# A change to a kernel

A Trainium2 kernel in raw Bass. Each change is traced through the code before it is run; then its result is given, and at the end why.

## The inputs

From the reference program:

~~~python
kernel_name = 'mk_adaln_d2_jaxref_r8_d7e0b1'
~~~

The reference program's inputs, by name, type and shape:

~~~text
L0_attn_x: float32 [1, 2048, 128]
L0_attn_W_q: float32 [128, 128]
L0_attn_W_dkv: float32 [128, 32]
L0_attn_W_uk: float32 [32, 128]
L0_attn_W_uv: float32 [32, 128]
L0_attn_W_o: float32 [128, 128]
L0_attn_ln_gamma: float32 [32]
L0_attn_ln_beta: float32 [32]
L0_ffn_Wr: float32 [8, 128]
L0_ffn_W1: float32 [8, 128, 512]
L0_ffn_W2: float32 [8, 512, 128]
L0_c: float32 [1, 128]
L0_wmod: float32 [128, 768]
L1_attn_Wq: float32 [16, 8, 8]
L1_attn_Wk: float32 [16, 8, 8]
L1_attn_Wv: float32 [16, 8, 8]
L1_attn_Wo: float32 [128, 128]
L1_ffn_gate_w: float32 [8, 128]
L1_ffn_expert_gate: float32 [8, 352, 128]
L1_ffn_expert_up: float32 [8, 352, 128]
L1_ffn_expert_down: float32 [8, 128, 352]
L1_ffn_shared_gate: float32 [352, 128]
L1_ffn_shared_up: float32 [352, 128]
L1_ffn_shared_down: float32 [128, 352]
L1_c: float32 [1, 128]
L1_wmod: float32 [128, 768]
~~~

## The kernel

This version passes the check below. Parts that the changes do not touch are left out, as marked.

~~~python
import numpy as np
import concourse.bass as bass
from concourse import mybir
from concourse.alu_op_type import AluOpType as ALU
from contextlib import ExitStack
F32 = mybir.dt.float32
BF = mybir.dt.bfloat16
U32 = mybir.dt.uint32
I32 = mybir.dt.int32
ACT = mybir.ActivationFunctionType
AX = mybir.AxisListType
P = 128
T = 2048
D = 128
H, HD = 16, 8
TILES = T // P
CH = 512
NC4 = T // CH
TPC = CH // P
# ... lines 20 to 25 stand in the diff
GH = 4
NG = H // GH
SHIFT0 = 96
MXBUF = 3
RTILES1 = 2 * T // P + E8 - 1
SLOTS = RTILES1 + 1
ROWS1 = SLOTS * P
F16 = mybir.dt.float16
C_ID, C_MN, C_MT, C_UP, C_BD, C_I8, C_IT, C_TH, C_IL, C_TK, C_TR, C_RS, C_IH, C_W = 0, 128, 256, 384, 512, 640, 648, 688, 704, 832, 864, 904, 1032, 1072
# ... lines 35 to 52 left out
def schedule():
# ... lines 54 to 71 left out
    while k < len(base) or s < NST or norms:
        b = len(rot) % MXBUF
        if norms and norms[0][0] <= pe or (k == len(base) and s == NST):
            _, kind, x = norms.pop(0)
# ... lines 76 to 133 left out
ORDER, ROT, _ = schedule()
# ... lines 135 to 137 left out
class Count:
    def __init__(self, sem):
        self.sem, self.value = sem, 0
# ... lines 141 to 143 left out
def open_first(nc, m, dram):
    with ExitStack() as ctx:
        sb = lambda n, s, d=F32: ctx.enter_context(nc.sbuf_tensor(n, s, d))
        free_q, free_k = (t[1][:].bitcast(F32).rearrange("p j t -> p (j t)") for t in (m.QS, m.KS))
        xn, hT = free_q[:, 0:T].rearrange("p (b d) -> p b d", d=D), free_q[:, T:2 * T]
# ... lines 149 to 156 left out
        ln = LayerNorm(nc, ctx, m, 0, xn)
        parts, bank = m.parts, m.bank
# ... lines 159 to 163 left out
        silu_done, bc_done, cols_ready, rows_ready, rows_out = (m.sem(n) for n in ("silu_done", "bc_done", "cols_ready", "rows_ready", "rows_out"))
        gates, modc_ready, weights_ready = Count(m.sem("gates_chain")), Count(m.sem("modc_ready")), m.sem("weights_ready")
# ... lines 166 to 181 left out
        with nc.Block() as block:
            @block.sync
            def _(sp):
# ... lines 185 to 211 left out
            def _(pe):
                def turn(c):
                    if c >= 2:
                        pe.wait_ge(ht_ready, c - 1)
                    ln.wait_chunk(pe, c)
                    for t4 in range(TPC):
                        mm = pe.transpose(bank[1 + c % 2][:, t4 * P:(t4 + 1) * P], xn[:, c * TPC + t4], m.consts[:, C_ID:C_ID + P])
                    mm.then_inc(turned, 1)
# ... lines 220 to 284 left out
            def _(act):
# ... lines 286 to 298 left out
                def split(n):
                    hi(n)
                    if n:
                        mid(n - 1)
# ... lines 303 to 322 left out
                for c in range(NC4):
                    act.wait_ge(latT_turned, c + 1)
                    act.activation(latT[:, cols(c)], bank[1 + c % 2][0:LAT], ACT.Identity, bias=m.lngb[:, 1:2],
                                   scale=m.lngb[:, 0:1]).then_inc(latT_ready, 1)
# ... lines 327 to 452 left out
class LayerNorm:
    def __init__(self, nc, ctx, m, n, xn):
        self.xn, self.taken = xn, 0
        self.roots = (0, NC4, NC4 + 1, 2 * NC4 + 1)[n]
        sb = lambda name, s: ctx.enter_context(nc.sbuf_tensor(f"{name}_ln{n}", s, F32))
        self.m, self.base = m, n * NC4
        self.st, self.mv = sb("st", [P, TILES, 6]), sb("mv", [P, TILES, 2])
        self.a, self.root, self.y, self.t, self.shift = (sb(k, [P, TILES]) for k in "a root y t shift".split())
        self.chain, self.var_ready, self.root_done, self.xn_ready = m.ln_chain, m.sem("ln_var"), m.sem("ln_root"), m.sem("ln_xn")
        self.shift_ready, self.shifts = m.sem("ln_shift"), n // 2 * NC4
# ... lines 463 to 495 left out
def open_second(nc, m, dram):
    with ExitStack() as ctx:
        sb = lambda name, s, d=F32: ctx.enter_context(nc.sbuf_tensor(f"{name}_pj1", s, d))
        hT, xn, got = sb("hT", [P, T]), sb("xn", [P, TILES, D]), sb("got", [P, TILES, 2, D])
        res = [sb(f"res{i}", [P, CH]) for i in range(2)]
        ln = LayerNorm(nc, ctx, m, 2, xn)
        parts, bank = m.parts, m.bank
# ... lines 503 to 505 left out
        turned, ht_ready, v_ready, v_out, proj_ready, hi_done, r_done, mid_done, lo_done = (m.sem("pj1_" + k) for k in names)
        product = lambda n: bank[4 + n % 4]
        cols = lambda c: slice(c * CH, (c + 1) * CH)
        with nc.Block() as block:
            @block.sync
            def _(sp):
                load_rows(sp, m, 0, dram, got)
                clear_shift(sp, m, dram, 0, m.sem("first_in0"))
                for c in range(2):
                    for i in range(2):
                        sp.wait_ge(lo_done, 2 * c + i + 1)
                        store(sp, m, 1, dram, i, cols(c), m.sem(f"stored{c}"))
                    if c == 0:
                        sp.wait_ge(m.sem("stored0"), 16 * 3)
                        load_q(sp, m, 1, dram, 0, cols(0), m.sem("first_in0"))
                        load_k(sp, m, 1, dram, 0, cols(0), m.sem("first_in0"))
                for i in range(2):
                    sp.wait_ge(lo_done, NS - 1 + i)
                    store(sp, m, 1, dram, i, slice(T // 2, T), m.sem("stored2"))
            @block.tensor
            def _(pe):
                def turn(c):
                    ln.wait_chunk(pe, c)
                    if c >= 2:
                        pe.wait_ge(ht_ready, c - 1)
                    for t4 in range(TPC):
                        mm = pe.transpose(bank[c % 2][:, t4 * P:(t4 + 1) * P], xn[:, c * TPC + t4], m.consts[:, C_ID:C_ID + P])
                    mm.then_inc(turned, 1)
# ... lines 534 to 615 left out
            def _(g):
                for n, (i, c) in enumerate(steps):
                    g.wait_ge(mid_done, n + 1)
                    g.tensor_tensor(parts[i][:, 2, cols(c)], res[n % 2][:], parts[i][:, 1, cols(c)], ALU.subtract).then_inc(lo_done, 1)
# ... lines 620 to 623 left out
def store(sp, m, L, dram, i, cols, done):
    dst = bass.AP(dram[f"{('q_parts', 'k_parts')[i]}{L}"].tensor, cols.start, [[T, P], [P * T, 3], [1, cols.stop - cols.start]])
    sp.dma_start(dst, m.parts[i][:, :, cols]).then_inc(done, 16)
# ... lines 627 to 673 left out
def attention(nc, m, L, dram, weight_loads, ln):
    with ExitStack() as ctx:
        sb = lambda name, s, d=F32: ctx.enter_context(nc.sbuf_tensor(f"{name}_at{L}", s, d))
# ... lines 677 to 704 left out
        with nc.Block() as block:
            @block.sync
            def _(sp):
# ... lines 708 to 726 left out
            def _(g):
# ... lines 728 to 752 left out
            def _(pe):
# ... lines 754 to 826 left out
                for item in ORDER:
# ... lines 828 to 831 left out
                    else:
                        _, s, half = item
# ... lines 834 to 838 left out
            def _(act):
# ... lines 840 to 844 left out
                for s, (g, Q, kb) in enumerate(STEPS):
                    off = step_off(s)
                    act.wait_ge(av_done, SB + s + 1)
                    for half in range(2):
                        act.wait_ge(st_ready[half], SB + s + 1)
                        act.activation(probs[:, s % 2, 2 * half:2 * half + 2, off:CH], st[half][:, :, off:CH], ACT.Exp,
                                       scale=SCALE).then_inc(exp_done[half], 1)
# ... lines 852 to 855 left out
            def _(v):
                if L == 0:
                    v.sem_inc(mx_free, MXBUF)
                for k, (kind, x) in enumerate(ROT):
# ... lines 860 to 879 left out
                    elif kind == "turn":
                        if x >= 4:
                            v.wait_ge(shift_set[x % 4], 16 * (L * (NU // 4) + x // 4))
                        v.tensor_copy(shrow[:, x % 4, :], buf[:].bitcast(BF)[0:2 * GH, 0:CH]).then_inc(shift_row, 1)
# ... lines 884 to 887 left out
                    elif kind == "out":
                        xs = m.x[:, x * TPC:(x + 1) * TPC].rearrange("p b d -> p (b d)")
                        v.tensor_tensor(xs, xs, buf[:], ALU.add).then_inc(mx_free, 1)
                        v.wait_ge(mx_free, RB + k + 1 + MXBUF)
                        ln.stats(v, x)
                    else:
                        g, Q = UNITS[x]
                        sums = buf[:].rearrange("p (q j c) -> p q j c", j=GH, c=32)
                        v.reciprocal(rec[:, x % 2], sums[:, :, :, HD]).then_inc(rec_ready, 1)
# ... lines 897 to 903 stand in the diff
        S3 = [P, TILES, E8]
        eq, cand, sel2 = (sb(k, S3) for k in "eq cand sel2".split())
        m1, m2, ix, sm, dif, ex = (sb(k, [P, TILES]) for k in "m1 m2 ix sm dif ex".split())
        both, run, based, rank = sb("both", [P, E8, TILES]), sb("run", [P, E8, TILES]), sb("based", [P, E8, TILES]), sb("rank", S3)
        shifted = sb("shifted", S3)
        ohs, ranked = sb("ohs", [P, 2, TILES, E8]), sb("ranked", [P, 2, TILES, E8])
        oh1, oh2 = ohs[:, 0], ohs[:, 1]
        slot, hi, lo = (sb(k, [P, 2 * TILES]) for k in "slot hi lo".split())
# ... lines 912 to 916 left out
        reach, zero8, ones = sb("reach", [P, 40]), sb("zero8", [P, P]), sb("ones", [P, P])
        xn = m.rows[:]
        ln.xn = xn
        lo_ready, hi_ready, found_ready = (m.sem("rt_" + n) for n in "lo hi found".split())
        grid = sb("grid", [P, 40, E8])
        turned, ht_ready, logits_ready, counted = (m.sem("rt_" + n) for n in "turned ht logits counted".split())
        both_ready, exp_in, exp_out, token_ready = (m.sem("rt_" + n) for n in "both exp_in exp_out token".split())
# ... lines 924 to 931 left out
        with nc.Block() as block:
            @block.sync
            def _(sp):
                for c in range(NC4):
                    ln.wait_chunk(sp, c)
                    sp.dma_start(dram[f"table{L}"].rearrange("(b p) d -> p b d", p=P)[:, c * TPC:(c + 1) * TPC],
                                 m.rows[:, c * TPC:(c + 1) * TPC]).then_inc(m.sem("rt_stored"), 16)
            @block.tensor
            def _(pe):
                def turn(c):
                    ln.wait_chunk(pe, c)
                    for t4 in range(TPC):
                        mm = pe.transpose(m.bank[c][:, t4 * P:(t4 + 1) * P], xn[:, c * TPC + t4], C[:, C_ID:C_ID + P])
                    mm.then_inc(turned, 1)
                turn(0)
                for c in range(NC4):
                    if c + 1 < NC4:
                        turn(c + 1)
                    pe.wait_ge(ht_ready, s4 + c + 1)
                    for b in range(c * TPC, (c + 1) * TPC):
                        mm = pe.matmul(m.bank[4][:, b * E8:(b + 1) * E8], hT[:, b * P:(b + 1) * P], m.wr[L], start=True, stop=True)
                mm.then_inc(logits_ready, 1)
                if shared:
                    shared.products(pe, 0, 2)
# ... lines 956 to 977 stand in the diff
                for c in range(NC4):
                    act.wait_ge(turned, s4 + c + 1)
                    act.activation(hT[:, c * CH:(c + 1) * CH], m.bank[c][:], ACT.Identity, bias=m.modc[:, 4 * L + 2:4 * L + 3],
                                   scale=m.modc[:, 4 * L + 3:4 * L + 4]).then_inc(ht_ready, 1)
                act.wait_ge(exp_in, L + 1)
                if L == 0:
                    act.activation(ex[:], dif[:], ACT.Exp).then_inc(exp_out, 1)
                else:
                    act.activation(f2(shifted[:]), f2(shifted[:]), ACT.Exp)
# ... lines 987 to 992 stand in the diff
                for c in range(NC4):
                    ln.normalise(v, c)
                v.memset(ones[:], 1.).then_inc(both_ready, 1)
                v.memset(zero8[:], 0.).then_inc(k.sem, 1)
                v.tensor_copy(m.iota[:], C[:, C_IL:C_IL + P]).then_inc(k.sem, 1)
                own = lambda n=1: v.wait_ge(k.sem, k.next(n))
                own(2)
                v.wait_ge(logits_ready, L + 1)
                for src, top, oh in ((val, m1, oh1), (sel2[:], m2, oh2)):
                    v.tensor_reduce(top[:], src, AX.X, ALU.max).then_inc(k.sem, 1)
# ... lines 1003 to 1005 left out
                    v.tensor_tensor(cand[:], eq[:], iota, ALU.mult).then_inc(k.sem, 1)
                    own()
                    v.tensor_reduce(ix[:], cand[:], AX.X, ALU.min).then_inc(k.sem, 1)
# ... lines 1009 to 1011 left out
                    if top is m1:
                        v.scalar_tensor_tensor(sel2[:], oh1, NEG, val, ALU.mult, ALU.add).then_inc(k.sem, 1)
# ... lines 1014 to 1024 left out
                if L == 1:
# ... lines 1026 to 1035 left out
                    v.scalar_tensor_tensor(based[:], base[:].unsqueeze(2).to_broadcast([P, E8, TILES]), float(P), run[:], ALU.mult, ALU.add).then_inc(k.sem, 1)
                    own()
                    total = based
                v.tensor_tensor(rank[:], total[:].rearrange("p e b -> p b e"), counts[:, 0:P].rearrange("p (e b) -> p b e", b=TILES), ALU.add).then_inc(k.sem, 1)
                own()
                v.tensor_tensor(ranked[:].rearrange("p i b e -> p i (b e)"), ohs[:].rearrange("p i b e -> p i (b e)"),
                                f2(rank[:]).unsqueeze(1).to_broadcast([P, 2, P]), ALU.mult).then_inc(k.sem, 1)
                own()
                v.tensor_reduce(slot[:], ranked[:].rearrange("p i b e -> p (i b) e"), AX.X, ALU.add).then_inc(k.sem, 1)
# ... lines 1045 to 1050 left out
                own()
                v.tensor_tensor(hi[:], slot[:], lo[:], ALU.subtract).then_inc(k.sem, 1)
                own()
                S32 = [P, 2 * TILES, SLOTS]
                v.tensor_tensor(is_hi[:], C[:, C_IH:C_IH + SLOTS].unsqueeze(1).to_broadcast(S32), hi[:].unsqueeze(2).to_broadcast(S32),
                                ALU.is_equal).then_inc(hi_ready, 1)
                for t in range(2 * TILES):
# ... lines 1058 to 1063 stand in the diff
                v.scalar_tensor_tensor(empty[:], found[0], 0., C[:, C_TR:C_TR + SLOTS], ALU.is_equal, ALU.mult).then_inc(k.sem, 1)
                own(2)
                v.scalar_tensor_tensor(row[:], found[0], 2., second[:], ALU.mult, ALU.add).then_inc(k.sem, 1)
                own()
                v.scalar_tensor_tensor(m.dest[:], row[:], -2., empty[:], ALU.add, ALU.add).then_inc(m.sem("rt_dest"), 1)
                v.wait_ge(exp_out, L + 1)
                if L == 0:
                    v.tensor_scalar(sm[:], ex[:], 1., None, ALU.add).then_inc(k.sem, 1)
                    own()
                else:
                    v.tensor_reduce(sm[:], shifted[:], AX.X, ALU.add).then_inc(k.sem, 1)
                    own()
                    v.tensor_scalar(sm[:], sm[:], 1e-20, 1., ALU.mult, ALU.add).then_inc(k.sem, 1)
                    own()
                    v.tensor_tensor(sm[:], sm[:], ex[:], ALU.add).then_inc(k.sem, 1)
                    own()
                    v.tensor_tensor(grid[:], C[:, C_IT:C_IT + 40].unsqueeze(2).to_broadcast([P, 40, E8]),
                                    texp[:].unsqueeze(1).to_broadcast([P, 40, E8]), ALU.is_ge).then_inc(k.sem, 1)
# ... lines 1082 to 1105 stand in the diff
    g.indirect_dma_start(out=dram[f"eo{L}"], out_offset=bass.IndirectOffsetOnAxis(ap=m.dest[:, n:n + 1], axis=0),
                         in_=rows, in_offset=None).then_inc(done, 16)
class SharedExpert:
    BANKS = (7, 6, 0, 2)
    def __init__(self, m, gw, uw, dw):
        self.m, self.gw, self.uw, self.dw = m, gw, uw, dw
        free = [q[:].bitcast(F32).rearrange("p j t -> p (j t)") for q in (m.QS[0], m.QS[1], m.KS[0])]
        place = lambda k: free[k // 8][:, k % 8 * CH:(k % 8 + 1) * CH]
        self.hid, self.up = [place(2 * n) for n in range(3 * NC4)], [place(2 * n + 1) for n in range(3 * NC4)]
        (self.gu_ready, self.act_out, self.hid_ready, self.down_ready, self.x_done, self.folded) = (
            m.sem("sh_" + n) for n in "gu act_out hid down x folded".split())
    def products(self, pe, first, last):
        m, S = self.m, E8
        for n in range(first, last):
            c, f = divmod(n, 3)
            o, w = BLOCKS1[f]
            if n >= 2:
                pe.wait_ge(self.act_out, 2 * (n - 1))
            for z, wt in enumerate((self.gw, self.uw)):
                mm = pe.matmul(m.bank[2 * (n % 2) + z][0:w], wt[:, S, o:o + w], m.hT[:, c * CH:(c + 1) * CH], start=True, stop=True)
            mm.then_inc(self.gu_ready, 1)
    def down(self, pe, c):
# ... lines 1128 to 1133 stand in the diff
            for f, (o, w) in enumerate(BLOCKS1):
                mm = pe.matmul(m.bank[self.BANKS[c]][:, t4 * P:(t4 + 1) * P], self.hid[3 * c + f][0:w, t4 * P:(t4 + 1) * P],
                               self.dw[0:w, S, f], start=f == 0, stop=f == 2)
        mm.then_inc(self.down_ready, 1)
    def on_act(self, act):
        for n in range(3 * NC4):
            w = BLOCKS1[n % 3][1]
            act.wait_ge(self.gu_ready, n + 1)
            act.activation(self.hid[n][0:w], self.m.bank[2 * (n % 2)][0:w], ACT.Silu).then_inc(self.act_out, 1)
            act.copy(self.up[n][0:w], self.m.bank[2 * (n % 2) + 1][0:w]).then_inc(self.act_out, 1)
# ... lines 1144 to 1357 stand in the diff
        added, written = m.sem("cb_added"), m.sem("cb_written")
        with nc.Block() as block:
            @block.vector
            def _(v):
                for c in range(NC4):
                    add_rows(v, m, 1, c, got)
            @block.scalar
            def _(act):
                for c in range(NC4):
                    scale_rows(act, m, 1, c, got)
            @block.sync
            def _(sp):
                load_rows(sp, m, 1, dram, got)
                for c in range(NC4):
                    sp.wait_ge(added, (TPC + 1) * (NC4 + c + 1))
                    sp.dma_start(out[0].rearrange("(b p) d -> p b d", p=P)[:, c * TPC:(c + 1) * TPC], m.x[:, c * TPC:(c + 1) * TPC]).then_inc(written, 16)
                sp.wait_ge(written, 16 * NC4)
class Memory:
    def __init__(self, nc, ctx):
        sb = lambda n, s, d=F32: ctx.enter_context(nc.sbuf_tensor(n, s, d))
        self.sems = {}
        self.new_sem = lambda n: ctx.enter_context(nc.semaphore(n))
        self.x, self.vall = sb("x", [P, TILES, D]), sb("vall", [P, TILES, D])
# ... lines 1381 to 1390 left out
        self.consts, self.wq, self.wdkv = at["consts"], at["wq0"], at["wdkv"]
# ... lines 1392 to 1396 left out
        self.modc, self.gates = sb("modc", [P, 8]), sb("gates", [P, 4, D])
        self.iota = sb("iota", [P, P], F16)
        self.token, self.dest, self.share = sb("token", [P, SLOTS], U32), sb("dest", [P, SLOTS], U32), sb("share", [P, 2, TILES])
        self.tile_expert = sb("tile_expert", [P, 40], I32)
        self.st = [ctx.enter_context(nc.psum_tensor(f"st{i}", [P, 2, CH], F32)) for i in range(2)]
        self.mxb = [ctx.enter_context(nc.psum_tensor(f"mx{i}", [P, CH], F32)) for i in range(MXBUF)]
        self.avb = ctx.enter_context(nc.psum_tensor("av", [P, CH], F32))
        self.bank = [self.st[0][:, 0], self.st[0][:, 1], self.st[1][:, 0], self.st[1][:, 1]] + [b[:] for b in self.mxb] + [self.avb[:]]
        self.ln_chain, self.pj_chain, self.rt_chain = (Count(self.sem(n)) for n in ("ln_chain", "pj_chain", "rt_chain"))
        self.weights_total = 0
    def sem(self, name):
        if name not in self.sems:
            self.sems[name] = self.new_sem(name)
        return self.sems[name]
def adaln_two_layers(nc, *aps):
    dram = dict(zip(INPUTS, aps))
    out = aps[-1]
    for L in range(2):
# ... lines 1415 to 1417 left out
        dram[f"eo{L}"] = nc.dram_tensor(f"eo{L}", [2 * T + (0, ROWS1)[L], D], F32).ap()
    with ExitStack() as ctx:
        m = Memory(nc, ctx)
        open_first(nc, m, dram)
        for L in range(2):
            if L:
                open_second(nc, m, dram)
            with ExitStack() as wctx:
                if L == 0:
                    w1 = m.weights[:, 0:E8 * FF0].rearrange("p (e f) -> p e f", f=FF0)
                    w2 = m.weights[:, E8 * FF0:2 * E8 * FF0].rearrange("p (k d) -> p k d", d=D)
                    weight_loads = [(w1[:, e], dram["w1"][e]) for e in range(E8)] + [
                        (w2[:, 4 * e:4 * e + 4], dram["w2"][e].rearrange("(k p) d -> p k d", p=P)) for e in range(E8)]
                else:
                    n1 = (E8 + 1) * FF1
                    gw, uw = (m.weights[:, i * n1:(i + 1) * n1].rearrange("p (e f) -> p e f", f=FF1) for i in range(2))
                    dw = m.weights[:, 2 * n1:2 * n1 + (E8 + 1) * 3 * D].rearrange("p (e k d) -> p e k d", k=3, d=D)
                    weight_loads = [(dst[:, 3 * z:3 * z + 3], dram[key][:, 3 * z:3 * z + 3])
                                    for z in range(3) for dst, key in ((gw, "gw"), (uw, "uw"), (dw, "dw"))]
                m.weights_total += len(weight_loads)
                ln = LayerNorm(nc, wctx, m, 2 * L + 1, None)
# ... lines 1439 to 1451 stand in the diff
    a = {k: np.asarray(v) for k, v in i.items()}
    q = np.arange(P)
    consts = np.zeros((P, C_W), np.float32)
    consts[:, C_ID:C_ID + P] = np.eye(P)
    consts[:, C_MN:C_MN + P] = np.where(q[None, :] <= q[:, None], 0, NEG)
    consts[:, C_MT:C_MT + P] = np.where(q[:, None] <= q[None, :], 0, NEG)
    consts[:, C_UP:C_UP + P] = np.where(q[:, None] < q[None, :], 0, -1)
    consts[:, C_RS:C_RS + P] = q[None, :] % TILES > 0
# ... lines 1460 to 1465 left out
    consts[:, C_TK:C_TK + 2 * TILES] = np.tile(P * np.arange(TILES), 2)[None, :] + q[:, None] + 1
# ... lines 1467 to 1473 left out
    dw = np.zeros((E8 + 1, 3 * P, D), np.float32)
    dw[:E8, :FF1] = a["L1_ffn_expert_down"].transpose(0, 2, 1)
    dw[E8, :FF1] = a["L1_ffn_shared_down"].T
    both = lambda e, s: np.concatenate([a[e], a[s][None]]).transpose(2, 0, 1)
# ... lines 1478 to 1490 left out
def kernel(**inputs):
# ... lines 1492 to 1496 left out
    for name in INPUTS:
        a = np.ascontiguousarray(laid[name])
        arrays[f"in_{name}_dram"] = a
        args.append(nc.dram_tensor(f"in_{name}_dram", a.shape, mybir.dt.from_np(a.dtype), kind="ExternalInput").ap())
    args.append(nc.dram_tensor("out_0_dram", (1, T, D), F32, kind="ExternalOutput").ap())
# ... lines 1502 to 1504 left out
~~~

## The check

Each version is built for the chip and then run in the instruction-level simulator with its race detector on. The run must end, and the outputs must be finite and agree with the reference within bounds. A version can fail by a data race, a semaphore race, a deadlock, NaN or inf, wrong values, a read of memory that it has not written, or a refusal by the build. The simulator fills memory that was never written with NaN and refuses most reads of bytes that still belong to an earlier tile.

## Change 1, to the kernel above

~~~diff
--- before.py
+++ after.py
@@ -20,6 +20,8 @@
 LAT = 32
 E8 = 8
 FF0, FF1 = 512, 352
+FB0, FB1 = FF0 // P, 3
+TAKEN1 = 12
 EPS = 1e-5
 NEG = -1e30
 SCALE = float(1 / np.sqrt(np.float32(HD)))
@@ -897,7 +899,7 @@
                         v.wait_ge(rec_ready, UB + x + 1)
                         v.tensor_tensor(att[:, TPC * Q:TPC * Q + TPC, GH * g:GH * g + GH], sums[:, :, :, 0:HD],
                                         rec[:, x % 2].unsqueeze(3).to_broadcast([P, TPC, GH, HD]), ALU.mult).then_inc(mx_free, 1)
-def route(nc, m, L, dram, ln, shared=None):
+def route(nc, m, L, dram, ln, experts, shared=None):
     with ExitStack() as ctx:
         sb = lambda name, s, d=F32: ctx.enter_context(nc.sbuf_tensor(f"{name}_rt{L}", s, d))
         hT = m.hT
@@ -956,22 +958,27 @@
                 pe.wait_ge(both_ready, 2 * L + 2)
                 pe.matmul(counts[:, 0:P], C[:, C_UP:C_UP + P], f2(both[:]), start=True, stop=True)
                 pe.matmul(counts[:, P:2 * P], ones[:], f2(both[:]), start=True, stop=True).then_inc(counted, 1)
-                if shared:
-                    shared.products(pe, 2, 7)
-                pe.wait_ge(hi_ready, L + 1)
-                for t8 in range(4):
-                    if shared:
-                        shared.products(pe, 7 + t8, 8 + t8)
+                def inverse(t8):
                     pe.wait_ge(lo_ready, L * 4 + t8 + 1)
                     for t in range(8 * t8, 8 * t8 + 8):
                         mm = pe.matmul(found[0], told[:, t], is_hi[:, t], start=t == 0, stop=t == 2 * TILES - 1, skip_group_check=True)
                         if t >= TILES:
                             mm = pe.matmul(found[1], told[:, t], is_hi[:, t], start=t == TILES, stop=t == 2 * TILES - 1, skip_group_check=True)
-                mm.then_inc(found_ready, 1)
+                    return mm
                 if shared:
-                    shared.products(pe, 11, 12)
+                    shared.products(pe, 2, 6)
+                pe.wait_ge(hi_ready, L + 1)
+                inverse(0)
+                if shared:
+                    shared.products(pe, 6, 7)
+                inverse(1)
+                inverse(2)
+                inverse(3).then_inc(found_ready, 1)
+                if shared:
+                    shared.products(pe, 7, 12)
                     for c in range(NC4):
                         shared.down(pe, c)
+                experts.on_tensor(pe)
             @block.scalar
             def _(act):
                 ln.take_root(act)
@@ -987,6 +994,7 @@
                     act.activation(ex[:], dif[:], ACT.Exp).then_inc(exp_out, 1)
                 if shared:
                     shared.on_act(act)
+                experts.on_act(act)
             @block.vector
             def _(v):
                 ln.invert(v)
@@ -1058,6 +1066,8 @@
                     ins = v.tensor_scalar(told[:, t], m.iota[:], lo[:, t:t + 1], C[:, C_TK + t:C_TK + t + 1], ALU.is_equal, ALU.mult)
                     if t % 8 == 7:
                         ins.then_inc(lo_ready, 1)
+                if shared:
+                    shared.hidden(v, 0, 6)
                 v.wait_ge(found_ready, L + 1)
                 v.tensor_scalar(m.token[:], found[0], -1., 0., ALU.add, ALU.max).then_inc(token_ready, 1)
                 v.tensor_scalar(second[:], found[1], 0., None, ALU.is_gt).then_inc(k.sem, 1)
@@ -1082,24 +1092,24 @@
                     own()
                     v.tensor_reduce(reach[:], grid[:], AX.X, ALU.add).then_inc(k.sem, 1)
                     own()
-                    v.tensor_scalar(m.tile_expert[:], reach[:], float(E8 - 1), None, ALU.min).then_inc(k.sem, 1)
-                    own()
+                    v.tensor_scalar(m.tile_expert[:], reach[:], float(E8 - 1), None, ALU.min).then_inc(m.sem("rt_experts"), 1)
                 v.reciprocal(m.share[:, 0], sm[:]).then_inc(k.sem, 1)
                 own()
                 v.tensor_tensor(m.share[:, 1], ex[:], m.share[:, 0], ALU.mult).then_inc(k.sem, 1)
                 own()
                 if shared:
-                    shared.on_vector(v)
+                    shared.hidden(v, 6, 3 * NC4)
+                    shared.add(v)
+                experts.on_vector(v)
             @block.gpsimd
             def _(g):
                 if shared:
                     shared.on_pool(g)
                 g.wait_ge(m.sem("rt_stored"), 16 * NC4 * (L + 1))
                 g.wait_ge(token_ready, L + 1)
-                for n in range(TPC):
-                    take(g, m, L, dram, n)
+                experts.on_pool(g)
 def take(g, m, L, dram, n):
-    e, t4 = (n % 4, 0) if L else (n // TPC % 4, n % TPC)
+    e, t4 = (n % TAKEN1, 0) if L else (n // TPC % 4, n % TPC)
     g.indirect_dma_start(out=m.got[e][:, t4], out_offset=None, in_=dram[f"table{L}"],
                          in_offset=bass.IndirectOffsetOnAxis(ap=m.token[:, n:n + 1], axis=0)).then_inc(m.sem(f"f{L}_taken{e}"), 16)
 def put(g, m, L, dram, n, rows, done):
@@ -1128,6 +1138,8 @@
         m, S = self.m, E8
         pe.wait_ge(self.folded, 1)
         pe.wait_ge(self.hid_ready, 3 * c + 3)
+        if c == 0:
+            pe.wait_ge(m.sem("rt_dest"), 2)
         if c >= 2:
             pe.wait_ge(self.act_out, 2 * (9 + c))
         for t4 in range(TPC):
@@ -1144,214 +1156,198 @@
     def on_pool(self, g):
         down = self.dw[:, E8]
         g.tensor_tensor(down, down, self.m.gates[:, 3:4, :].to_broadcast([P, 3, D]), ALU.mult).then_inc(self.folded, 1)
-    def on_vector(self, v):
-        for n in range(3 * NC4):
+    def hidden(self, v, first, last):
+        for n in range(first, last):
             w = BLOCKS1[n % 3][1]
             v.wait_ge(self.act_out, 2 * n + 2)
             v.tensor_tensor(self.hid[n][0:w], self.hid[n][0:w], self.up[n][0:w], ALU.mult).then_inc(self.hid_ready, 1)
+    def add(self, v):
         for c in range(NC4):
             v.wait_ge(self.down_ready, c + 1)
             xs = self.m.x[:, c * TPC:(c + 1) * TPC].rearrange("p b d -> p (b d)")
             v.tensor_tensor(xs, xs, self.m.bank[self.BANKS[c]], ALU.add).then_inc(self.x_done, 1)
             v.wait_ge(self.x_done, c + 1)
-def experts0(nc, m, dram, w1, w2):
-    with ExitStack() as ctx:
-        sb = lambda name, s, d=F32: ctx.enter_context(nc.sbuf_tensor(f"{name}_f0", s, d))
-        rows = m.got
-        hT = [sb(f"hTf{i}", [P, CH]) for i in range(2)]
-        hid = [sb(f"hid{i}", [P, TPC, CH]) for i in range(2)]
-        eo = [sb(f"eo{i}", [P, TPC, D]) for i in range(4)]
-        taken, stored = [m.sem(f"f0_taken{i}") for i in range(4)], [m.sem(f"f0_stored{i}") for i in range(4)]
-        turned, ht_ready, up_ready, hid_ready, down_ready, eo_ready = (m.sem("f0_" + n) for n in "turned ht up hid down eo".split())
-        FB = FF0 // P
-        bank = m.bank
-        with nc.Block() as block:
-            @block.gpsimd
-            def _(g):
-                def take_expert(e):
-                    if e >= 4:
-                        g.wait_ge(turned, e - 3)
-                    for t4 in range(TPC):
-                        take(g, m, 0, dram, e * TPC + t4)
-                for e in range(1, 4):
-                    take_expert(e)
-                g.wait_ge(m.sem("rt_dest"), 1)
-                for e in range(E8):
-                    for t4 in range(TPC):
-                        g.wait_ge(eo_ready, e * TPC + t4 + 1)
-                        put(g, m, 0, dram, e * TPC + t4, eo[e % 4][:, t4], stored[e % 4])
-                    if e + 4 < E8:
-                        take_expert(e + 4)
-                for i in range(4):
-                    g.wait_ge(stored[i], 16 * TPC * E8 // 4)
-            @block.tensor
-            def _(pe):
-                def turn(e):
-                    pe.wait_ge(taken[e % 4], 16 * TPC * (e // 4 + 1))
-                    for t4 in range(TPC):
-                        mm = pe.transpose(bank[e % 2][:, t4 * P:(t4 + 1) * P], rows[e % 4][:, t4], m.consts[:, C_ID:C_ID + P])
-                    mm.then_inc(turned, 1)
-                turn(0)
-                for e in range(E8):
-                    pe.wait_ge(ht_ready, e + 1)
-                    for f in range(FB):
-                        if e:
-                            pe.wait_ge(hid_ready, (e - 1) * FB + f + 1)
-                        pe.matmul(bank[2 + f][:], w1[:, e, f * P:(f + 1) * P], hT[e % 2][:], start=True, stop=True).then_inc(up_ready, 1)
-                    if e + 1 < E8:
-                        turn(e + 1)
-                    if e >= 2:
-                        pe.wait_ge(eo_ready, (e - 1) * TPC)
-                    for t4 in range(TPC):
-                        for f in range(FB):
-                            if t4 == 0:
-                                pe.wait_ge(hid_ready, e * FB + f + 1)
-                            mm = pe.matmul(bank[6 + e % 2][:, t4 * P:(t4 + 1) * P], hid[e % 2][:, f, t4 * P:(t4 + 1) * P], w2[:, e * FB + f],
-                                           start=f == 0, stop=f == FB - 1)
-                    mm.then_inc(down_ready, 1)
-            @block.scalar
-            def _(act):
-                def modulate(e):
-                    act.wait_ge(turned, e + 1)
-                    act.activation(hT[e % 2][:], bank[e % 2][:], ACT.Identity, bias=m.modc[:, 2:3], scale=m.modc[:, 3:4]).then_inc(ht_ready, 1)
-                modulate(0)
-                for e in range(E8):
-                    for f in range(FB):
-                        if e >= 2 and f == 0:
-                            act.wait_ge(down_ready, e - 1)
-                        act.wait_ge(up_ready, e * FB + f + 1)
-                        act.activation(hid[e % 2][:, f], bank[2 + f][:], ACT.Gelu).then_inc(hid_ready, 1)
-                    if e + 1 < E8:
-                        modulate(e + 1)
-            @block.vector
-            def _(v):
-                for e in range(E8):
-                    if e >= 4:
-                        v.wait_ge(stored[e % 4], 16 * TPC * (e // 4))
-                    v.wait_ge(down_ready, e + 1)
-                    for t4 in range(TPC):
-                        v.tensor_tensor(eo[e % 4][:, t4], bank[6 + e % 2][:, t4 * P:(t4 + 1) * P], m.gates[:, 1], ALU.mult).then_inc(eo_ready, 1)
+class Experts0:
+    def __init__(self, nc, ctx, m, dram, w1, w2):
+        sb = lambda n, s, d=F32: ctx.enter_context(nc.sbuf_tensor(f"{n}_f0", s, d))
+        self.m, self.dram, self.w1, self.w2, self.rows = m, dram, w1, w2, m.got
+        self.hT = [m.vall[:, 4 * i:4 * i + 4].rearrange("p b d -> p (b d)") for i in range(2)]
+        self.hid = [sb(f"hid{i}", [P, TPC, CH]) for i in range(2)]
+        self.eo = [m.hT[:, i * CH:(i + 1) * CH].rearrange("p (b d) -> p b d", d=D) for i in range(4)]
+        self.taken, self.stored = [m.sem(f"f0_taken{i}") for i in range(4)], [m.sem(f"f0_stored{i}") for i in range(4)]
+        (self.turned, self.ht_ready, self.up_ready, self.hid_ready, self.down_ready, self.eo_ready) = (
+            m.sem("f0_" + n) for n in "turned ht up hid down eo".split())
+    def on_pool(self, g):
+        def take_expert(e):
+            if e >= 4:
+                g.wait_ge(self.turned, e - 3)
+            for t4 in range(TPC):
+                take(g, self.m, 0, self.dram, e * TPC + t4)
+        for e in range(4):
+            take_expert(e)
+        g.wait_ge(self.m.sem("rt_dest"), 1)
+        for e in range(E8):
+            for t4 in range(TPC):
+                g.wait_ge(self.eo_ready, e * TPC + t4 + 1)
+                put(g, self.m, 0, self.dram, e * TPC + t4, self.eo[e % 4][:, t4], self.stored[e % 4])
+            if e + 4 < E8:
+                take_expert(e + 4)
+        for i in range(4):
+            g.wait_ge(self.stored[i], 16 * TPC * E8 // 4)
+    def on_tensor(self, pe):
+        m, bank, rows, hT, hid = self.m, self.m.bank, self.rows, self.hT, self.hid
+        def turn(e):
+            pe.wait_ge(self.taken[e % 4], 16 * TPC * (e // 4 + 1))
+            for t4 in range(TPC):
+                mm = pe.transpose(bank[e % 2][:, t4 * P:(t4 + 1) * P], rows[e % 4][:, t4], m.consts[:, C_ID:C_ID + P])
+            mm.then_inc(self.turned, 1)
+        turn(0)
+        for e in range(E8):
+            pe.wait_ge(self.ht_ready, e + 1)
+            for f in range(FB0):
+                if e:
+                    pe.wait_ge(self.hid_ready, (e - 1) * FB0 + f + 1)
+                pe.matmul(bank[2 + f][:], self.w1[:, e, f * P:(f + 1) * P], hT[e % 2][:], start=True, stop=True).then_inc(self.up_ready, 1)
+            if e + 1 < E8:
+                turn(e + 1)
+            if e >= 2:
+                pe.wait_ge(self.eo_ready, (e - 1) * TPC)
+            elif e == 0:
+                pe.wait_ge(m.sem("rt_dest"), 1)
+            for t4 in range(TPC):
+                for f in range(FB0):
+                    if t4 == 0:
+                        pe.wait_ge(self.hid_ready, e * FB0 + f + 1)
+                    mm = pe.matmul(bank[6 + e % 2][:, t4 * P:(t4 + 1) * P], hid[e % 2][:, f, t4 * P:(t4 + 1) * P], self.w2[:, e * FB0 + f],
+                                   start=f == 0, stop=f == FB0 - 1)
+            mm.then_inc(self.down_ready, 1)
+    def on_act(self, act):
+        m, bank, hT, hid = self.m, self.m.bank, self.hT, self.hid
+        def modulate(e):
+            act.wait_ge(self.turned, e + 1)
+            act.activation(hT[e % 2][:], bank[e % 2][:], ACT.Identity, bias=m.modc[:, 2:3], scale=m.modc[:, 3:4]).then_inc(self.ht_ready, 1)
+        modulate(0)
+        for e in range(E8):
+            for f in range(FB0):
+                if e >= 2 and f == 0:
+                    act.wait_ge(self.down_ready, e - 1)
+                act.wait_ge(self.up_ready, e * FB0 + f + 1)
+                act.activation(hid[e % 2][:, f], bank[2 + f][:], ACT.Gelu).then_inc(self.hid_ready, 1)
+            if e + 1 < E8:
+                modulate(e + 1)
+    def on_vector(self, v):
+        for e in range(E8):
+            if e >= 4:
+                v.wait_ge(self.stored[e % 4], 16 * TPC * (e // 4))
+            v.wait_ge(self.down_ready, e + 1)
+            for t4 in range(TPC):
+                v.tensor_tensor(self.eo[e % 4][:, t4], self.m.bank[6 + e % 2][:, t4 * P:(t4 + 1) * P], self.m.gates[:, 1],
+                                ALU.mult).then_inc(self.eo_ready, 1)
 BLOCKS1 = [(0, P), (P, P), (2 * P, FF1 - 2 * P)]
-def experts1(nc, m, dram, gw, uw, dw):
-    with ExitStack() as ctx:
-        sb = lambda name, s, d=F32: ctx.enter_context(nc.sbuf_tensor(f"{name}_f1", s, d))
-        rows = [r[:, 0] for r in m.got]
-        hT = [sb(f"hTt{i}", [P, P]) for i in range(2)]
-        sg = [sb(f"sg{i}", [P, FF1]) for i in range(2)]
-        hid = [sb(f"hid{i}", [P, FF1]) for i in range(2)]
-        hidT = [sb(f"hidT{i}", [P, 3, P]) for i in range(2)]
-        eo = [sb(f"eo{i}", [P, D]) for i in range(4)]
-        taken, stored = [m.sem(f"f1_taken{i}") for i in range(4)], [m.sem(f"f1_stored{i}") for i in range(4)]
-        (turned, ht_ready, gu_ready, silu_done, hid_ready, hid_turned, hidT_ready, down_ready, eo_ready) = (
+class Experts1:
+    def __init__(self, nc, ctx, m, dram, gw, uw, dw):
+        sb = lambda n, s, d=F32: ctx.enter_context(nc.sbuf_tensor(f"{n}_f1", s, d))
+        self.m, self.dram, self.gw, self.uw, self.dw, self.rows = m, dram, gw, uw, dw, [r[:, 0] for r in m.got]
+        self.hT, self.sg, self.hid = ([sb(f"{k}{i}", [P, w]) for i in range(2)] for k, w in (("hTt", P), ("sg", FF1), ("hidt", FF1)))
+        self.hidT = [sb(f"hidT{i}", [P, FB1, P]) for i in range(2)]
+        self.eo = [sb(f"eo{i}", [P, D]) for i in range(4)]
+        self.taken, self.stored = [m.sem(f"f1_taken{i}") for i in range(TAKEN1)], [m.sem(f"f1_stored{i}") for i in range(4)]
+        (self.turned, self.ht_ready, self.gu_ready, self.silu_done, self.hid_ready, self.hid_turned, self.hidT_ready, self.down_ready, self.eo_ready) = (
             m.sem("f1_" + n) for n in "turned ht gu silu hid hid_turned hidT down eo".split())
-        G, U, X, O = m.bank[0:2], m.bank[2:4], m.bank[4:6], m.bank[6:8]
-        N, ident = RTILES1, m.consts[:, C_ID:C_ID + P]
-        Q4 = ROWS1 // P // 4
-        with nc.Block() as block:
-            @block.gpsimd
-            def _(g):
-                g.wait_ge(m.sem("rt_dest"), 2)
-                for n in range(4, N + 7):
-                    if n < N:
-                        g.wait_ge(turned, n - 3)
-                        take(g, m, 1, dram, n)
-                    if n >= 7:
-                        g.wait_ge(eo_ready, n - 6)
-                        put(g, m, 1, dram, n - 7, eo[(n - 7) % 4][:], stored[(n - 7) % 4])
-                for z in range(4):
-                    g.wait_ge(stored[z], 16 * len(range(z, N, 4)))
-            @block.tensor
-            def _(pe):
-                expert = lambda n: pe.value_load(m.tile_expert[0:1, bass.ds(n, 1)], min_val=0, max_val=E8 - 1)
-                def turn(z, q):
-                    pe.wait_ge(taken[z], 16 * (q + 1))
-                    pe.transpose(X[z % 2][:, 0:P], rows[z], ident).then_inc(turned, 1)
-                def gate_up(n, z):
-                    e = expert(n)
-                    pe.wait_ge(ht_ready, n + 1)
-                    pe.matmul(G[z % 2][:, 0:FF1], hT[z % 2][:], gw[:, bass.ds(e, 1), :], start=True, stop=True)
-                    pe.matmul(U[z % 2][:, 0:FF1], hT[z % 2][:], uw[:, bass.ds(e, 1), :], start=True, stop=True).then_inc(gu_ready, 1)
-                def turn_hidden(n, z, later=True):
-                    if later:
-                        pe.wait_ge(ht_ready, n + 3)
-                    pe.wait_ge(hid_ready, n + 1)
-                    for f, (o, w) in enumerate(BLOCKS1):
-                        mm = pe.transpose(X[z % 2][0:w, (f + 1) * P:(f + 2) * P], hid[z % 2][:, o:o + w], ident)
-                    mm.then_inc(hid_turned, 1)
-                def down(n, z, reused=True):
-                    e = expert(n)
-                    if reused:
-                        pe.wait_ge(eo_ready, n - 1)
-                    pe.wait_ge(hidT_ready, n + 1)
-                    for f, (o, w) in enumerate(BLOCKS1):
-                        mm = pe.matmul(O[z % 2][:, 0:P], hidT[z % 2][0:w, f], dw[0:w, bass.ds(e, 1), f], start=f == 0, stop=f == 2)
-                    mm.then_inc(down_ready, 1)
-                turn(0, 0)
-                turn(1, 0)
-                gate_up(0, 0)
-                for n in range(1, 5):
-                    turn((n + 1) % 4, (n + 1) // 4)
-                    gate_up(n, n % 4)
-                    turn_hidden(n - 1, (n - 1) % 4)
-                    if n >= 2:
-                        down(n - 2, (n - 2) % 4, n >= 4)
-                with pe.Fori(1, Q4 - 1) as i:
-                    for z in range(1, 5):
-                        turn((z + 1) % 4, i + (z + 1) // 4)
-                        gate_up(4 * i + z, z % 4)
-                        turn_hidden(4 * i + z - 1, (z - 1) % 4)
-                        down(4 * i + z - 2, (z - 2) % 4)
-                for n in range(4 * Q4 - 3, N):
-                    if n + 1 < N:
-                        turn((n + 1) % 4, (n + 1) // 4)
-                    gate_up(n, n % 4)
-                    turn_hidden(n - 1, (n - 1) % 4, n + 1 < N)
-                    down(n - 2, (n - 2) % 4)
-                turn_hidden(N - 1, (N - 1) % 4, False)
-                down(N - 2, (N - 2) % 4)
-                down(N - 1, (N - 1) % 4)
-            @block.scalar
-            def _(act):
-                def modulate(n, z):
-                    act.wait_ge(turned, n + 1)
-                    act.activation(hT[z % 2][:], X[z % 2][:, 0:P], ACT.Identity, bias=m.modc[:, 6:7], scale=m.modc[:, 7:8]).then_inc(ht_ready, 1)
-                def silu(n, z, reused=True):
-                    if reused:
-                        act.wait_ge(hid_ready, n - 1)
-                    act.wait_ge(gu_ready, n + 1)
-                    act.activation(sg[z % 2][:], G[z % 2][:, 0:FF1], ACT.Silu).then_inc(silu_done, 1)
-                modulate(0, 0)
-                for n in range(4):
-                    modulate(n + 1, n + 1)
-                    silu(n, n, n >= 2)
-                with act.Fori(1, Q4 - 1) as i:
-                    for z in range(4):
-                        modulate(4 * i + z + 1, z + 1)
-                        silu(4 * i + z, z)
-                for n in range(4 * Q4 - 4, N):
-                    if n + 1 < N:
-                        modulate(n + 1, n + 1)
-                    silu(n, n)
-            @block.vector
-            def _(v):
-                def hidden(n):
-                    v.wait_ge(silu_done, n + 1)
-                    v.tensor_tensor(hid[n % 2][:], U[n % 2][:, 0:FF1], sg[n % 2][:], ALU.mult).then_inc(hid_ready, 1)
-                def hidden_turned(n):
-                    v.wait_ge(hid_turned, n + 1)
-                    v.tensor_copy(hidT[n % 2][:], X[n % 2][:, P:4 * P].rearrange("p (f t) -> p f t", t=P)).then_inc(hidT_ready, 1)
-                def finish(n):
-                    if n >= 4:
-                        v.wait_ge(stored[n % 4], 16 * (n // 4))
-                    v.wait_ge(down_ready, n + 1)
-                    v.tensor_tensor(eo[n % 4][:], O[n % 2][:, 0:P], m.gates[:, 3], ALU.mult).then_inc(eo_ready, 1)
-                for n in range(N + 2):
-                    if n < N:
-                        hidden(n)
-                    if 1 <= n <= N:
-                        hidden_turned(n - 1)
-                    if n >= 2:
-                        finish(n - 2)
+        self.G, self.U, self.X, self.O = m.bank[0:2], m.bank[2:4], m.bank[4:6], m.bank[6:8]
+    def on_pool(self, g):
+        def store(n):
+            g.wait_ge(self.eo_ready, n + 1)
+            put(g, self.m, 1, self.dram, n, self.eo[n % 4][:], self.stored[n % 4])
+        for n in range(TAKEN1):
+            take(g, self.m, 1, self.dram, n)
+        g.wait_ge(self.m.sem("rt_dest"), 2)
+        for n in range(RTILES1):
+            if n + TAKEN1 < RTILES1:
+                g.wait_ge(self.turned, n + 1)
+                take(g, self.m, 1, self.dram, n + TAKEN1)
+            store(n)
+        for z in range(4):
+            g.wait_ge(self.stored[z], 16 * len(range(z, RTILES1, 4)))
+    def on_tensor(self, pe):
+        m, ident = self.m, self.m.consts[:, C_ID:C_ID + P]
+        def turn(n):
+            pe.wait_ge(self.taken[n % TAKEN1], 16 * (n // TAKEN1 + 1))
+            if n >= 2:
+                pe.wait_ge(self.ht_ready, n - 1)
+            pe.transpose(self.X[n % 2][:, 0:P], self.rows[n % TAKEN1], ident).then_inc(self.turned, 1)
+        def gate_up(n, e):
+            if n < 2:
+                pe.wait_ge(m.sem("sh_x"), NC4)
+            else:
+                pe.wait_ge(self.hid_ready, n - 1)
+            pe.wait_ge(self.ht_ready, n + 1)
+            for bank, wt in ((self.G, self.gw), (self.U, self.uw)):
+                mm = pe.matmul(bank[n % 2][:, 0:FF1], self.hT[n % 2][:], wt[:, bass.ds(e, 1), 0:FF1], start=True, stop=True)
+            mm.then_inc(self.gu_ready, 1)
+        def turn_hidden(n):
+            if n >= 2:
+                pe.wait_ge(self.hidT_ready, n - 1)
+            if n + 2 < RTILES1:
+                pe.wait_ge(self.ht_ready, n + 3)
+            pe.wait_ge(self.hid_ready, n + 1)
+            for f, (o, w) in enumerate(BLOCKS1):
+                mm = pe.transpose(self.X[n % 2][0:w, (f + 1) * P:(f + 2) * P], self.hid[n % 2][:, o:o + w], ident)
+            mm.then_inc(self.hid_turned, 1)
+        def down(n, e):
+            if n >= 2:
+                pe.wait_ge(self.eo_ready, n - 1)
+            pe.wait_ge(self.hidT_ready, n + 1)
+            for f, (o, w) in enumerate(BLOCKS1):
+                mm = pe.matmul(self.O[n % 2][:, 0:P], self.hidT[n % 2][0:w, f], self.dw[0:w, bass.ds(e, 1), f], start=f == 0, stop=f == FB1 - 1)
+            mm.then_inc(self.down_ready, 1)
+        turn(0)
+        pe.wait_ge(m.sem("rt_experts"), 1)
+        expert = []
+        for n in range(RTILES1 + 2):
+            if n + 1 < RTILES1:
+                turn(n + 1)
+            if n < RTILES1:
+                expert.append(pe.value_load(m.tile_expert[0:1, n:n + 1], min_val=0, max_val=E8 - 1))
+                gate_up(n, expert[n])
+            if 1 <= n <= RTILES1:
+                turn_hidden(n - 1)
+            if n >= 2:
+                down(n - 2, expert[n - 2])
+    def on_act(self, act):
+        m = self.m
+        def modulate(n):
+            act.wait_ge(self.turned, n + 1)
+            if n >= 2:
+                act.wait_ge(self.gu_ready, n - 1)
+            act.activation(self.hT[n % 2][:], self.X[n % 2][:, 0:P], ACT.Identity, bias=m.modc[:, 6:7], scale=m.modc[:, 7:8]).then_inc(self.ht_ready, 1)
+        modulate(0)
+        for n in range(RTILES1):
+            if n + 1 < RTILES1:
+                modulate(n + 1)
+            if n >= 2:
+                act.wait_ge(self.hid_ready, n - 1)
+            act.wait_ge(self.gu_ready, n + 1)
+            act.activation(self.sg[n % 2][:], self.G[n % 2][:, 0:FF1], ACT.Silu).then_inc(self.silu_done, 1)
+    def on_vector(self, v):
+        for n in range(RTILES1 + 2):
+            if n < RTILES1:
+                if n >= 2:
+                    v.wait_ge(self.hid_turned, n - 1)
+                v.wait_ge(self.silu_done, n + 1)
+                v.tensor_tensor(self.hid[n % 2][:], self.U[n % 2][:, 0:FF1], self.sg[n % 2][:], ALU.mult).then_inc(self.hid_ready, 1)
+            if 1 <= n <= RTILES1:
+                k = n - 1
+                if k >= 2:
+                    v.wait_ge(self.down_ready, k - 1)
+                v.wait_ge(self.hid_turned, k + 1)
+                v.tensor_copy(self.hidT[k % 2][:], self.X[k % 2][:, P:4 * P].rearrange("p (f t) -> p f t", t=P)).then_inc(self.hidT_ready, 1)
+            if n >= 2:
+                k = n - 2
+                if k >= 4:
+                    v.wait_ge(self.stored[k % 4], 16 * (k // 4))
+                v.wait_ge(self.down_ready, k + 1)
+                v.tensor_tensor(self.eo[k % 4][:], self.O[k % 2][:, 0:P], self.m.gates[:, 3], ALU.mult).then_inc(self.eo_ready, 1)
 def combine(nc, m, dram, out):
     with ExitStack() as ctx:
         got = ctx.enter_context(nc.sbuf_tensor("got_cb", [P, TILES, 2, D], F32))
@@ -1439,13 +1435,11 @@
                 attention(nc, m, L, dram, weight_loads, ln)
                 m.hT = wctx.enter_context(nc.sbuf_tensor(f"hT{L}", [P, T], F32))
                 m.rows = wctx.enter_context(nc.sbuf_tensor(f"rows{L}", [P, TILES, D], F32))
-                m.got = [wctx.enter_context(nc.sbuf_tensor(f"taken{L}_{z}", [P, TPC, D], F32)) for z in range(4)]
+                m.got = [wctx.enter_context(nc.sbuf_tensor(f"taken{L}_{z}", [P, (TPC, 1)[L], D], F32)) for z in range((4, TAKEN1)[L])]
                 if L == 0:
-                    route(nc, m, L, dram, ln)
-                    experts0(nc, m, dram, w1, w2)
+                    route(nc, m, L, dram, ln, Experts0(nc, wctx, m, dram, w1, w2))
                 else:
-                    route(nc, m, L, dram, ln, SharedExpert(m, gw, uw, dw))
-                    experts1(nc, m, dram, gw, uw, dw)
+                    route(nc, m, L, dram, ln, Experts1(nc, wctx, m, dram, gw, uw, dw), SharedExpert(m, gw, uw, dw))
         combine(nc, m, dram, out)
 INPUTS = ["x", "mod", "pack", "lpack", "cos", "sin", "zo", "zrow", "w1", "w2", "gw", "uw", "dw"]
 def layout(i):
~~~

### Trace

1. Hunks in order.
 - Constants: FB0=4, FB1=3, TAKEN1=12.
 - `route` takes an `experts` object.
 - PE in `route`: shared products regrouped to (2,6), (6,7), (7,12) around four `inverse` calls, then `experts.on_tensor`.
 - Act: `experts.on_act` appended.
 - Vector: `shared.hidden(v, 0, 6)` moved before `found_ready`; `tile_expert` now increments `rt_experts`; then `hidden(6,12)`, `add`, `experts.on_vector`.
 - Pool: `experts.on_pool`; `take` uses `n % TAKEN1` in layer 1.
 - `down` gains a wait on `rt_dest` 2.
 - `experts0` and `experts1` become classes without a Block of their own; layer 0 places `hT` in `m.vall` and `eo` in `m.hT`; layer 1 has no `Fori`.
 - `m.got`: twelve [P,1,D] buffers in layer 1.

2. Layer 1, PE against Act and Vector in the regrouped section: can they wait in a ring? Products n=2..5 wait `act_out` 2, 4, 6, 8, which Act gives in `on_act` after `exp_in` and the exponentials. Vector's `hidden(0,6)` waits `act_out` up to 12, so it needs products 0..5. All six are issued before `pe.wait_ge(hi_ready, L + 1)`, and none needs Vector's later work. Then `inverse(0)`, product 6 (`act_out` 10), `inverse(1..3)` and `found_ready`. All `lo_ready` increments precede `hidden` on Vector. No ring appears, provided `exp_in` is raised before the `told` loop; that line is left out, but Act needs nothing from PE before it except work already issued.

3. Early `hidden` raises `hid_ready` to 6 before Vector reads `found`. Can `down(0)` and `down(1)` overwrite `found` in banks 7 or 6? `if c == 0: pe.wait_ge(m.sem("rt_dest"), 2)` stands before both in PE order. `rt_dest` rises once per layer, on the instruction that writes `m.dest` after the last `found` reads. Banks 7 and 6 are covered whichever holds `found`. `down(2)` uses bank 0 after `act_out` 22, and `down(3)` uses bank 2 after 24; those are the drains of products 10 and 11.

4. Vector's chain: the increment and the `own()` on `tile_expert` leave together, so `k` stays in step. `reciprocal` reads `sm`, already owned. PE reads `tile_expert` only after `rt_experts` 1, raised once, in layer 1 only.

5. Layer 0, PE banks. `turn(0)` writes bank 0; the route's Act has read it, since PE waited `ht_ready` for all four chunks. The `up` matmuls use banks 2..5, and bank 4 held the logits. Is the Vector read of them over? The first `up` needs Act's `modulate(0)`, which needs `turned`, the gathers, and `token_ready`. That increment comes after `found_ready`; logits and `counts` were read before it with `own()` between. Bank 6 for `down` waits `rt_dest` 1, and bank 7 follows in PE order. The bank of `found` is on left-out lines; the guards placed on 6 and 7 agree with it lying there.

6. Layer 0 aliases. `eo` in `m.hT`: the only printed layer-0 readers are the logits matmuls, and Vector passed `logits_ready`. `hT` in `m.vall`: attention ended in an earlier Block, no printed line of `route` names `vall`, and `told`, whose placement is left out, is last read by the `inverse` matmuls before `found_ready`, which `modulate(0)` follows through `token_ready`, the gathers and `turned`. Four slots of 512 columns fill the 2048 of `m.hT`; two slices of 4×128 are 512 columns each. Pool ends on `stored[i]` 16·4·8/4 = 128, so no DMA reads `hT` after the Block.

7. Layer 0 loops. Pool gathers experts 0..3 (four DMAs each, awaited at 64), waits `rt_dest`, stores e, then gathers e+4 after `turned` e+1. At e=4 Vector waits `stored[0]` 64, which the first four puts give. PE at e=0 turns expert 1 before waiting `rt_dest`; Vector reaches `dest` without expert work. The last trip, e=7, takes no new gather.

8. Layer 1 gathers: RTILES1 = 39. Pool takes 0..11; at n it waits `turned` n+1 and takes n+12 into slot n%12, just transposed. Each slot's semaphore has one DMA in flight: n=0 awaits 16, n=12 awaits 32, n=38 (slot 2) awaits 64. The last take is at n=26. `stored` ends at 160, 160, 160, 144, matching `len(range(z, 39, 4))`.

9. Layer 1, PE entering the experts. `turn(0)` writes bank 4 and `turn(1)` bank 5, both after `rt_dest` 2, so Vector's logits and counts reads are past. `gate_up(0)` and `gate_up(1)` write banks 0..3 after `sh_x` 4, which follows the last shared add; `down` uses 6 and 7 later still. `self.x_done` is indeed named `sh_x`.

10. PE and Act pipeline.
 - n=0: `turn(1)`, `gate_up(0)` on `ht_ready` 1.
 - n=1: `turn(2)` needs `ht_ready` 1; `gate_up(1)` needs 2; `turn_hidden(0)` needs `ht_ready` 3, from `modulate(2)`, which needs `turned` 3 and `gu_ready` 1. Both are met.
 - n=20: `turn(21)` needs `ht_ready` 20; `gate_up(20)` needs `hid_ready` 19; `turn_hidden(19)` needs `hidT_ready` 18 and `ht_ready` 22; `modulate(21)` needs `turned` 22 and `gu_ready` 20. `down(18)` needs `eo_ready` 17. Each comes from earlier issued work.
 - n=38: no turn; `turn_hidden(37)` skips the wait since 39 < 39 is false. n=39 and 40 drain.

11. Do PE and Vector meet in an X bank? `turn(n+3)` writes the bank from which Vector copies hidden n−1. PE passed `down(n-1)` at trip n+1, with `hidT_ready` n, before `turn(n+3)` at n+2. Act's `modulate(n+1)` reads that bank before `turn_hidden(n-1)`, by `ht_ready` n+2. U and G reuse waits `hid_ready` n−1; `hid` waits `hid_turned`; `hidT` waits `down_ready`; O waits `eo_ready`; `hT` waits `gu_ready`. All close at distance two.

12. The last BLOCKS1 block has 96 rows, while the copy takes all 128 partitions of columns 384:512. The extra rows hold older contents of banks 4 and 5, and `down` uses only `[0:w]`.

13. Build limits. Layer 0 keeps 16 KiB of `hid` alive beside route buffers; layer 1 keeps 1024 + 2816 + 2816 + 3072 + 2048 = 11,776 bytes. The base total cannot be formed. Nine semaphore names are added and the Trainium skill states 256 per core; the count in use is unprinted. There are 39 `value_load` calls on PE, each value used up to two trips later; whether registers are released is not shown.

14. No ordering fault was found. The riskiest new access is the shared `down` writing banks 7 and 6 while Vector may still read `found`; the `rt_dest` 2 wait closes it. Residual risk is a build refusal over registers or space. The forecast is a pass.

Verdict before the run: it passes the check (chance of passing: 71 in 100).

### Result

The version passed the check.

## Why change 1 passed

A near version failed with a data race:

~~~text
PsumBankConflict: PSUM bank conflict (core 0): PE WRITE(av) and the earlier DVE READ(av) both use PSUM bank 7, partitions 0-31, and nothing orders them: the earlier instruction is DVE instruction #2497 and engine PE is only synchronized with DVE instructions through #2490.
[cut]
~~~

From that version to this one:

~~~diff
--- before.py
+++ after.py
@@ -1139,4 +1139,6 @@
         pe.wait_ge(self.folded, 1)
         pe.wait_ge(self.hid_ready, 3 * c + 3)
+        if c == 0:
+            pe.wait_ge(m.sem("rt_dest"), 2)
         if c >= 2:
             pe.wait_ge(self.act_out, 2 * (9 + c))
~~~

The risky place is layer 1, where `shared.hidden(v, 0, 6)` now runs on Vector before `v.wait_ge(found_ready, L + 1)`. It raises `hid_ready` to 6. The waits of `down(0)` and `down(1)`, on `hid_ready` 3 and 6, can therefore be met before Vector reads `found`. `BANKS = (7, 6, 0, 2)` sends those two products to banks 7 and 6.

What keeps it right is `if c == 0: pe.wait_ge(m.sem("rt_dest"), 2)`. Layer 0 raised `rt_dest` once. The second increment sits on the write of `m.dest`, whose inputs come from the `found` reads through `own()` waits, and the `m.token` read of `found[0]` stands before those reads in Vector's order, so both banks are free by then. PE runs `down(1)` after `down(0)`, so one wait covers both.

The near version lacks only those two lines. Its run stopped on a PE write of bank 7 against an earlier DVE read that PE's waits did not reach: synchronized through #2490, reader #2497. The read is likely one of `found[0]`, whose placement is not printed.

Before the change, every `hid_ready` increment followed the `rt_dest` increment in Vector's order, which protected the same banks. The rule, from the PSUM page and the message: two engines on one bank and quadrant need an ordering wait.

On a chip. No chip run of this version is shown, and a pass in the simulator leaves that open.

The trace in hindsight. Step 3 decided it: it saw that the early `hidden` raises `hid_ready` to 6 before `found` is read, and closed banks 7 and 6 with the `rt_dest` wait, the very lines the near version lacks. The recounts agree: 39 tiles, last take at n=26, `stored` totals 160, 160, 160, 144, and 11,776 bytes. Step 2 rested on the left-out line that raises `exp_in`, and step 5 on the left-out placement of `found`; step 3 covered banks 7 and 6 whichever held it. The pass settles step 13's doubts about space, semaphores and registers for this build, and step 2's about a ring. The message puts the conflicting DVE read in bank 7, which fits step 3.

To carry over. When work that raises a semaphore is moved ahead of PSUM reads on the same engine, check whether a consumer of that semaphore overwrites those banks. If it does, look for a separate wait tied to a point after the reads.
